# A change to a kernel

A Trainium2 kernel in Tile for eight cores. Each change is traced through the code before it is run; then its result is given, and at the end why.

## The reference

~~~python
import numpy as np
import jax
import jax.numpy as jnp
def _softmax(x, axis=-1):
    return jax.nn.softmax(x, axis=axis)
def _gelu(x):
    return jax.nn.gelu(x, approximate=True)
def _silu(x):
    return jax.nn.silu(x)
def _sigmoid(x):
    return jax.nn.sigmoid(x)
def _layernorm(x, axis=-1, eps=1e-05):
    m = jnp.mean(x, axis=axis, keepdims=True)
    v = jnp.var(x, axis=axis, keepdims=True)
    return (x - m) / jnp.sqrt(v + eps)
def _scatter_add(tgt, idx, src, axis=0):
    return tgt.at[idx].add(src)
def _segment_sum(src, seg, n):
    return jax.ops.segment_sum(src, seg, n)
kernel_name = 'mk_rec_standalone_d1_rec_r8_17ae1a'
def setup_float32(seed: int=0):
    np.random.seed(seed)
    _w = jnp.asarray
    def _rec_inputs():
        import jax
        import jax.numpy as jnp
        _rk = jax.random.key(0)
        r_x = -0.000104943 + 0.999951 * jax.random.normal(jax.random.fold_in(_rk, 1), (1024, 24, 1024), jnp.float32)
        return r_x
    r_x = _rec_inputs()
    def _L0_rec_setup():
        import jax, jax.numpy as jnp
        import numpy as np
        B = 1024
        T = 24
        S = 1024
        key = jax.random.key(0)
        k1, k2, k3, k4, k5 = jax.random.split(key, 5)
        x = jax.random.normal(k1, (B, T, S), dtype=jnp.float32)
        W1 = jax.random.normal(k2, (S, T), dtype=jnp.float32) * (1.0 / np.sqrt(T))
        b1 = jax.random.normal(k3, (S,), dtype=jnp.float32) * 0.01
        W2 = jax.random.normal(k4, (S, S), dtype=jnp.float32) * (1.0 / np.sqrt(S))
        b2 = jax.random.normal(k5, (S,), dtype=jnp.float32) * 0.01
        return {'x': x, 'W1': W1, 'b1': b1, 'W2': W2, 'b2': b2}
    _L0_rec_all = _L0_rec_setup()
    _L0_rec_in = {k: v for k, v in _L0_rec_all.items() if k in ('W1', 'b1', 'W2', 'b2')}
    del _L0_rec_all
    return {'r_x': r_x, 'L0_rec_W1': _L0_rec_in['W1'], 'L0_rec_b1': _L0_rec_in['b1'], 'L0_rec_W2': _L0_rec_in['W2'], 'L0_rec_b2': _L0_rec_in['b2']}
def reference_float32(r_x, L0_rec_W1, L0_rec_b1, L0_rec_W2, L0_rec_b2):
    import jax
    import jax.numpy as jnp
    def _L0_rec_ref(x, W1, b1, W2, b2):
        import jax, jax.numpy as jnp
        import numpy as np
        B = 1024
        T = 24
        S = 1024
        h = jax.nn.sigmoid(jnp.einsum('bts,st->bs', x, W1) + b1)
        return h @ W2.T + b2
    y = _L0_rec_ref(r_x, L0_rec_W1, L0_rec_b1, L0_rec_W2, L0_rec_b2)
    return y
_drawn_inputs = setup_float32
def setup_float32(seed=0):
    import zlib
    import numpy as np
    out = dict(_drawn_inputs(seed))
    spreads = {}
    factors = {'L0_rec_b1': 8.0, 'L0_rec_b2': 3.149}
    for name, (base, spread) in spreads.items():
        noise = np.random.default_rng([zlib.crc32(name.encode()), seed]).standard_normal(out[name].shape)
        drawn = base * np.exp(spread * noise) if base else spread * noise
        out[name] = jnp.asarray(drawn.astype(out[name].dtype))
    for name, factor in factors.items():
        out[name] = (out[name] * factor).astype(out[name].dtype)
    return out
def setup_inputs():
    return {k: jnp.asarray(v).astype(jnp.bfloat16) for k, v in setup_float32(0).items()}
def reference(**inputs):
    out = reference_float32(**{k: v.astype(jnp.float32) for k, v in inputs.items()})
    return jax.tree.map(lambda v: v.astype(jnp.bfloat16), out)
~~~

## The kernel

This version passes the check below.

~~~python
from concourse import bass, mybir
from concourse.libnrt import (
    PhysicalAddress,
    get_dma_mask_from_physical,
    logical_to_physical_core_id,
)
from concourse.masks import make_identity
DT = mybir.dt.bfloat16
F32 = mybir.dt.float32
ALU = mybir.AluOpType
ACTF = mybir.ActivationFunctionType
T, S, O = 24, 512, 1024
G, RB = 8, 32
TJ = 4
TH = T // TJ
NC_S = S // 128
NQ = 4
OQ = O // NQ
def input_shard_spec():
    return {
        "r_x": (("core_a", "core_b"), None, "hbm"),
        "L0_rec_W1": ("hbm", None),
        "L0_rec_b1": ("hbm",),
        "L0_rec_W2": (None, "hbm"),
    }
def kernel(tc, ins, outs):
    nc = tc.nc
    x, W1, b1, W2, b2 = (ins[k] for k in ("r_x", "L0_rec_W1", "L0_rec_b1", "L0_rec_W2", "L0_rec_b2"))
    out = outs[0]
    pid = nc.partition_id()
    with (
        tc.sbuf_pool(name="const", bufs=1) as cp,
        tc.sbuf_pool(name="xs", bufs=3) as xp,
        tc.sbuf_pool(name="work", bufs=2) as wp,
        tc.psum_pool(name="psw", bufs=2) as psw,
        tc.psum_pool(name="psz", bufs=2) as psz,
        tc.psum_pool(name="psy", bufs=2) as psy,
    ):
        w1s = cp.tile([128, NC_S, T], DT, name="w1s")
        b1s = cp.tile([NC_S, 128], DT, name="b1s")
        b2s = cp.tile([1, O], DT, name="b2s")
        w2s = cp.tile([128, 8, S], DT, name="w2s")
        nc.sync.dma_start(out=w1s[:], in_=W1[:, :].rearrange("(c p) t -> p c t", p=128))
        nc.scalar.dma_start(out=b1s[:], in_=b1[:].rearrange("(c p) -> c p", p=128))
        nc.scalar.dma_start(out=b2s[:], in_=b2[:].rearrange("(a o) -> a o", a=1))
        ident = cp.tile([128, 128], DT, name="ident")
        make_identity(nc, ident[:])
        mask = cp.tile([128, RB], DT, name="mask")
        nc.vector.memset(mask[:], 1.0)
        nc.gpsimd.affine_select(out=mask[:], in_=mask[:], compare_op=ALU.is_ge, fill=0.0, base=0,
                                pattern=[[-TJ, RB]], channel_multiplier=1)
        nc.gpsimd.affine_select(out=mask[:], in_=mask[:], compare_op=ALU.is_ge, fill=0.0, base=TJ - 1,
                                pattern=[[TJ, RB]], channel_multiplier=-1)
        sel = cp.tile([NC_S, NC_S, RB], DT, name="sel")
        nc.vector.memset(sel[:], 1.0)
        nc.gpsimd.affine_select(out=sel[:], in_=sel[:], compare_op=ALU.is_equal, fill=0.0, base=0,
                                pattern=[[-1, NC_S], [0, RB]], channel_multiplier=1)
        half = cp.tile([1, RB], DT, name="half")
        nc.vector.memset(half[:], 0.5)
        w1r = cp.tile([128, TH, S], DT, name="w1r")
        rep = cp.tile([T, TH, RB, TJ], DT, name="rep")
        nc.vector.memset(rep[:], 1.0)
        nc.gpsimd.affine_select(out=rep[:], in_=rep[:], compare_op=ALU.is_equal, fill=0.0, base=0,
                                pattern=[[-1, TH], [0, RB], [-TH, TJ]], channel_multiplier=1)
        pt1 = psw.tile([T, S], DT, name="pt")
        for c in range(NC_S):
            nc.tensor.transpose(pt1[:, c * 128:(c + 1) * 128], w1s[:, c, :], ident[:])
        w1t = cp.tile([T, S], DT, name="w1t")
        nc.scalar.copy(w1t[:], pt1[:])
        for th in range(TH):
            pw = psw.tile([128, S], F32, name="pw")
            nc.tensor.matmul(pw[:], lhsT=rep[:, th].rearrange("t b j -> t (b j)"), rhs=w1t[:], start=True, stop=True)
            if th % 2:
                nc.scalar.copy(w1r[:, th, :], pw[:])
            else:
                nc.vector.tensor_copy(w1r[:, th, :], pw[:])
        xs = x[:, :, :].rearrange("(g b) (j h) s -> g (b j) h s", b=RB, h=TH)
        w2t = cp.tile([128, NC_S, O], DT, name="w2t")
        ysb = cp.tile([128, G, OQ], DT, name="ysb")
        recv = cp.tile([128, 8, G, OQ], DT, name="recv")
        for g in range(G):
            xt = xp.tile([128, TH, S], DT, name="xt")
            nc.sync.dma_start(out=xt[:], in_=xs[g])
            if g == 0:
                nc.sync.dma_start(out=w2s[:], in_=W2[:, :].rearrange("(c p) s -> p c s", p=128))
                for c in range(NC_S):
                    pt = psw.tile([128, O], DT, name="pt")
                    for oc in range(8):
                        nc.tensor.transpose(pt[:, oc * 128:(oc + 1) * 128], w2s[:, oc, c * 128:(c + 1) * 128], ident[:])
                    nc.scalar.copy(w2t[:, c, :], pt[:])
            pz = psz.tile([128, NC_S, RB], F32, name="pz")
            nc.tensor.matmul(pz[:], lhsT=b1s[:], rhs=sel[:], start=True, stop=False)
            for h in range(0, TH, 3):
                nc.vector.tensor_tensor(out=xt[:, h:h + 3], in0=xt[:, h:h + 3], in1=w1r[:, h:h + 3], op=ALU.mult)
            for h in range(TH):
                for c in range(NC_S):
                    nc.tensor.matmul(pz[:, c, :], lhsT=xt[:, h, c * 128:(c + 1) * 128], rhs=mask[:],
                                     start=False, stop=(h == TH - 1 and c == NC_S - 1))
            ht = wp.tile([128, NC_S, RB], DT, name="ht")
            nc.scalar.activation(ht[:], pz[:], ACTF.Sigmoid)
            py = psy.tile([128, OQ], F32, name="py")
            for j in range(NQ):
                nc.tensor.matmul(py[32 * j:32 * j + 32, :], lhsT=half[:], rhs=b2s[:, j * OQ:(j + 1) * OQ],
                                 start=True, stop=False, tile_position=(0, 32 * j))
            for c in range(NC_S):
                for j in range(NQ):
                    nc.tensor.matmul(py[32 * j:32 * j + 32, :], lhsT=ht[:, c, :], rhs=w2t[:, c, j * OQ:(j + 1) * OQ],
                                     start=False, stop=(c == NC_S - 1), tile_position=(0, 32 * j))
            nc.vector.tensor_copy(ysb[:, g, :], py[:])
        with tc.collective(replica_groups=[list(range(8))], shared_outs=[recv[:]], sems=1) as cc:
            (arr,) = cc.sems
            for arm in tc.SwitchCoreId([mybir.EngineType.Pool]):
                rank = arm.logical % 8
                to = PhysicalAddress.from_phys(
                    logical_to_physical_core_id(arm.logical - rank, arm.node_id_4), node_id=arm.node_id_4)
                m = get_dma_mask_from_physical(arm.pa.phys, to.phys)
                cc.remote_dma(recv[:, rank], ysb[:], remote_sem=arr, pid=to.pnc, routing_id=to.rid, dma_engine_mask=m)
                if rank == 0:
                    cc.wait_inc(arr, 4 * 16 + 4 * 8, acquire=[recv[:]])
        osb = cp.tile([128, G, 4, OQ], DT, name="osb")
        with tc.If(pid == 0):
            ov = out[:, :].rearrange("(q g b) (j o) -> g j b q o", g=G, b=RB, j=NQ)
            for g in range(G):
                nc.vector.tensor_tensor(out=osb[:, g], in0=recv[:, 0::2, g], in1=recv[:, 1::2, g], op=ALU.add)
                for j in range(NQ):
                    eng = nc.sync if j % 2 == 0 else nc.scalar
                    eng.dma_start(out=ov[g, j], in_=osb[32 * j:32 * j + 32, g])
~~~

## The check

Each version is built for the chip and then run in the instruction-level simulator with its race detector on. The run must end, and the outputs must be finite and agree with the reference within bounds. A version can fail by a data race, a semaphore race, a deadlock, NaN or inf, wrong values, a read of memory that it has not written, or a refusal by the build. The simulator fills memory that was never written with NaN and refuses most reads of bytes that still belong to an earlier tile. Tile gives a tile its slot at its first write; tiles of one tag take their slots in the order in which the code first writes them, while other ready work may be reordered; a deadlock over slots is found when the kernel is built.

## Change 1, to the kernel above

~~~diff
--- before.py
+++ after.py
@@ -9,20 +9,18 @@
 F32 = mybir.dt.float32
 ALU = mybir.AluOpType
 ACTF = mybir.ActivationFunctionType
-T, S, O = 24, 512, 1024
-G, RB = 8, 32
-TJ = 4
+T, S, O = 24, 1024, 1024
+R = 128
+RB = 16
+TJ = 8
 TH = T // TJ
-NC_S = S // 128
+C = S // 128
 NQ = 4
 OQ = O // NQ
+GROUPS = [2, 2, 2, 1, 1]
+XBUFS = 4
 def input_shard_spec():
-    return {
-        "r_x": (("core_a", "core_b"), None, "hbm"),
-        "L0_rec_W1": ("hbm", None),
-        "L0_rec_b1": ("hbm",),
-        "L0_rec_W2": (None, "hbm"),
-    }
+    return {"r_x": (("core_a", "core_b", "hbm"), None, None)}
 def kernel(tc, ins, outs):
     nc = tc.nc
     x, W1, b1, W2, b2 = (ins[k] for k in ("r_x", "L0_rec_W1", "L0_rec_b1", "L0_rec_W2", "L0_rec_b2"))
@@ -30,98 +28,118 @@
     pid = nc.partition_id()
     with (
         tc.sbuf_pool(name="const", bufs=1) as cp,
-        tc.sbuf_pool(name="xs", bufs=3) as xp,
+        tc.sbuf_pool(name="xs", bufs=XBUFS) as xp,
         tc.sbuf_pool(name="work", bufs=2) as wp,
         tc.psum_pool(name="psw", bufs=2) as psw,
         tc.psum_pool(name="psz", bufs=2) as psz,
         tc.psum_pool(name="psy", bufs=2) as psy,
     ):
-        w1s = cp.tile([128, NC_S, T], DT, name="w1s")
-        b1s = cp.tile([NC_S, 128], DT, name="b1s")
+        w1s = cp.tile([128, C, T], DT, name="w1s")
+        b1s = cp.tile([C, 128], DT, name="b1s")
         b2s = cp.tile([1, O], DT, name="b2s")
-        w2s = cp.tile([128, 8, S], DT, name="w2s")
-        nc.sync.dma_start(out=w1s[:], in_=W1[:, :].rearrange("(c p) t -> p c t", p=128))
+        nc.sync.dma_start(out=w1s[:], in_=W1[:, :].rearrange("(p c) t -> p c t", c=C))
+        w2s = []
+        for k in range(4):
+            w = cp.tile([128, 2, S], DT, name=f"w2s{k}")
+            nc.sync.dma_start(out=w[:], in_=W2[256 * k:256 * k + 256, :].rearrange("(c p) s -> p c s", p=128))
+            w2s.append(w)
         nc.scalar.dma_start(out=b1s[:], in_=b1[:].rearrange("(c p) -> c p", p=128))
         nc.scalar.dma_start(out=b2s[:], in_=b2[:].rearrange("(a o) -> a o", a=1))
         ident = cp.tile([128, 128], DT, name="ident")
         make_identity(nc, ident[:])
+        rep = cp.tile([T, TH, RB, TJ], DT, name="rep")
+        nc.vector.memset(rep[:], 1.0)
+        nc.gpsimd.affine_select(out=rep[:], in_=rep[:], compare_op=ALU.is_equal, fill=0.0, base=0,
+                                pattern=[[-1, TH], [0, RB], [-TH, TJ]], channel_multiplier=1)
         mask = cp.tile([128, RB], DT, name="mask")
         nc.vector.memset(mask[:], 1.0)
         nc.gpsimd.affine_select(out=mask[:], in_=mask[:], compare_op=ALU.is_ge, fill=0.0, base=0,
                                 pattern=[[-TJ, RB]], channel_multiplier=1)
         nc.gpsimd.affine_select(out=mask[:], in_=mask[:], compare_op=ALU.is_ge, fill=0.0, base=TJ - 1,
                                 pattern=[[TJ, RB]], channel_multiplier=-1)
-        sel = cp.tile([NC_S, NC_S, RB], DT, name="sel")
+        sel = cp.tile([C, C, 32], DT, name="sel")
         nc.vector.memset(sel[:], 1.0)
         nc.gpsimd.affine_select(out=sel[:], in_=sel[:], compare_op=ALU.is_equal, fill=0.0, base=0,
-                                pattern=[[-1, NC_S], [0, RB]], channel_multiplier=1)
-        half = cp.tile([1, RB], DT, name="half")
-        nc.vector.memset(half[:], 0.5)
+                                pattern=[[-1, C], [0, 32]], channel_multiplier=1)
+        ones = cp.tile([1, 32], DT, name="ones")
+        nc.vector.memset(ones[:], 1.0)
         w1r = cp.tile([128, TH, S], DT, name="w1r")
-        rep = cp.tile([T, TH, RB, TJ], DT, name="rep")
-        nc.vector.memset(rep[:], 1.0)
-        nc.gpsimd.affine_select(out=rep[:], in_=rep[:], compare_op=ALU.is_equal, fill=0.0, base=0,
-                                pattern=[[-1, TH], [0, RB], [-TH, TJ]], channel_multiplier=1)
-        pt1 = psw.tile([T, S], DT, name="pt")
-        for c in range(NC_S):
-            nc.tensor.transpose(pt1[:, c * 128:(c + 1) * 128], w1s[:, c, :], ident[:])
-        w1t = cp.tile([T, S], DT, name="w1t")
-        nc.scalar.copy(w1t[:], pt1[:])
+        pt1 = psw.tile([T, C, 128], DT, name="pt")
+        for c in range(C):
+            nc.tensor.transpose(pt1[:, c, :], w1s[:, c, :], ident[:])
+        w1t = cp.tile([T, 128, C], DT, name="w1t")
+        nc.vector.tensor_copy(w1t[:].rearrange("t p c -> t c p"), pt1[:])
         for th in range(TH):
-            pw = psw.tile([128, S], F32, name="pw")
-            nc.tensor.matmul(pw[:], lhsT=rep[:, th].rearrange("t b j -> t (b j)"), rhs=w1t[:], start=True, stop=True)
-            if th % 2:
-                nc.scalar.copy(w1r[:, th, :], pw[:])
+            for hf in range(2):
+                pw = psw.tile([128, 512], F32, name="pw")
+                nc.tensor.matmul(pw[:], lhsT=rep[:, th].rearrange("t b j -> t (b j)"),
+                                 rhs=w1t[:].rearrange("t p c -> t (p c)")[:, 512 * hf:512 * hf + 512],
+                                 start=True, stop=True)
+                if hf:
+                    nc.scalar.copy(w1r[:, th, 512:], pw[:])
+                else:
+                    nc.vector.tensor_copy(w1r[:, th, :512], pw[:])
+        w2t = cp.tile([128, C, O], DT, name="w2t")
+        for oc in range(8):
+            pt = psw.tile([128, C, 128], DT, name="pt")
+            for c in range(C):
+                nc.tensor.transpose(pt[:, c, :], w2s[oc // 2][:, oc % 2, c * 128:(c + 1) * 128], ident[:])
+            if oc % 2:
+                nc.scalar.copy(w2t[:, :, oc * 128:oc * 128 + 128], pt[:])
             else:
-                nc.vector.tensor_copy(w1r[:, th, :], pw[:])
+                nc.vector.tensor_copy(w2t[:, :, oc * 128:oc * 128 + 128], pt[:])
         xs = x[:, :, :].rearrange("(g b) (j h) s -> g (b j) h s", b=RB, h=TH)
-        w2t = cp.tile([128, NC_S, O], DT, name="w2t")
-        ysb = cp.tile([128, G, OQ], DT, name="ysb")
-        recv = cp.tile([128, 8, G, OQ], DT, name="recv")
-        for g in range(G):
-            xt = xp.tile([128, TH, S], DT, name="xt")
-            nc.sync.dma_start(out=xt[:], in_=xs[g])
-            if g == 0:
-                nc.sync.dma_start(out=w2s[:], in_=W2[:, :].rearrange("(c p) s -> p c s", p=128))
-                for c in range(NC_S):
-                    pt = psw.tile([128, O], DT, name="pt")
-                    for oc in range(8):
-                        nc.tensor.transpose(pt[:, oc * 128:(oc + 1) * 128], w2s[:, oc, c * 128:(c + 1) * 128], ident[:])
-                    nc.scalar.copy(w2t[:, c, :], pt[:])
-            pz = psz.tile([128, NC_S, RB], F32, name="pz")
-            nc.tensor.matmul(pz[:], lhsT=b1s[:], rhs=sel[:], start=True, stop=False)
-            for h in range(0, TH, 3):
-                nc.vector.tensor_tensor(out=xt[:, h:h + 3], in0=xt[:, h:h + 3], in1=w1r[:, h:h + 3], op=ALU.mult)
-            for h in range(TH):
-                for c in range(NC_S):
-                    nc.tensor.matmul(pz[:, c, :], lhsT=xt[:, h, c * 128:(c + 1) * 128], rhs=mask[:],
-                                     start=False, stop=(h == TH - 1 and c == NC_S - 1))
-            ht = wp.tile([128, NC_S, RB], DT, name="ht")
+        ys, recvs = [], []
+        g = 0
+        for k, n in enumerate(GROUPS):
+            nr = n * RB
+            pz = psz.tile([128, C, nr], F32, name="pz")
+            nc.tensor.matmul(pz[:], lhsT=b1s[:], rhs=sel[:, :, :nr], start=True, stop=False)
+            for i in range(n):
+                xt = xp.tile([128, TH, S], DT, name="xt")
+                nc.sync.dma_start(out=xt[:], in_=xs[g])
+                g += 1
+                for h in range(TH):
+                    nc.vector.tensor_tensor(out=xt[:, h], in0=xt[:, h], in1=w1r[:, h], op=ALU.mult)
+                for h in range(TH):
+                    for c in range(C):
+                        nc.tensor.matmul(pz[:, c, i * RB:i * RB + RB], lhsT=xt[:, h, c * 128:(c + 1) * 128], rhs=mask[:],
+                                         start=False, stop=(i == n - 1 and h == TH - 1 and c == C - 1))
+            ht = wp.tile([128, C, nr], DT, name="ht")
             nc.scalar.activation(ht[:], pz[:], ACTF.Sigmoid)
             py = psy.tile([128, OQ], F32, name="py")
             for j in range(NQ):
-                nc.tensor.matmul(py[32 * j:32 * j + 32, :], lhsT=half[:], rhs=b2s[:, j * OQ:(j + 1) * OQ],
+                nc.tensor.matmul(py[32 * j:32 * j + nr, :], lhsT=ones[:, :nr], rhs=b2s[:, j * OQ:(j + 1) * OQ],
                                  start=True, stop=False, tile_position=(0, 32 * j))
-            for c in range(NC_S):
+            for c in range(C):
                 for j in range(NQ):
-                    nc.tensor.matmul(py[32 * j:32 * j + 32, :], lhsT=ht[:, c, :], rhs=w2t[:, c, j * OQ:(j + 1) * OQ],
-                                     start=False, stop=(c == NC_S - 1), tile_position=(0, 32 * j))
-            nc.vector.tensor_copy(ysb[:, g, :], py[:])
-        with tc.collective(replica_groups=[list(range(8))], shared_outs=[recv[:]], sems=1) as cc:
-            (arr,) = cc.sems
+                    nc.tensor.matmul(py[32 * j:32 * j + nr, :], lhsT=ht[:, c, :], rhs=w2t[:, c, j * OQ:(j + 1) * OQ],
+                                     start=False, stop=(c == C - 1), tile_position=(0, 32 * j))
+            y = cp.tile([128, OQ], DT, name=f"y{k}")
+            if nr == 32:
+                nc.scalar.copy(y[:], py[:])
+            else:
+                for j in range(NQ):
+                    eng = nc.scalar.copy if j % 2 else nc.vector.tensor_copy
+                    eng(y[32 * j:32 * j + nr], py[32 * j:32 * j + nr])
+            ys.append((y, nr))
+            recvs.append(cp.tile([128, 8, OQ], DT, name=f"recv{k}"))
+        with tc.collective(replica_groups=[list(range(8))], shared_outs=[r[:] for r in recvs], sems=len(GROUPS)) as cc:
             for arm in tc.SwitchCoreId([mybir.EngineType.Pool]):
                 rank = arm.logical % 8
                 to = PhysicalAddress.from_phys(
                     logical_to_physical_core_id(arm.logical - rank, arm.node_id_4), node_id=arm.node_id_4)
                 m = get_dma_mask_from_physical(arm.pa.phys, to.phys)
-                cc.remote_dma(recv[:, rank], ysb[:], remote_sem=arr, pid=to.pnc, routing_id=to.rid, dma_engine_mask=m)
+                for (y, nr), recv, sem in zip(ys, recvs, cc.sems):
+                    cc.remote_dma(recv[:, rank], y[:], remote_sem=sem, pid=to.pnc, routing_id=to.rid, dma_engine_mask=m)
                 if rank == 0:
-                    cc.wait_inc(arr, 4 * 16 + 4 * 8, acquire=[recv[:]])
-        osb = cp.tile([128, G, 4, OQ], DT, name="osb")
+                    for recv, sem in zip(recvs, cc.sems):
+                        cc.wait_inc(sem, 4 * 16 + 4 * 8, acquire=[recv[:]])
         with tc.If(pid == 0):
-            ov = out[:, :].rearrange("(q g b) (j o) -> g j b q o", g=G, b=RB, j=NQ)
-            for g in range(G):
-                nc.vector.tensor_tensor(out=osb[:, g], in0=recv[:, 0::2, g], in1=recv[:, 1::2, g], op=ALU.add)
+            ov = out[:, :].rearrange("(q r) (j o) -> j r q o", q=8, j=NQ)
+            r0 = 0
+            for (y, nr), recv in zip(ys, recvs):
                 for j in range(NQ):
                     eng = nc.sync if j % 2 == 0 else nc.scalar
-                    eng.dma_start(out=ov[g, j], in_=osb[32 * j:32 * j + 32, g])
+                    eng.dma_start(out=ov[j, r0:r0 + nr], in_=recv[32 * j:32 * j + nr])
+                r0 += nr
~~~

### Trace

1. The diff, in order.
 - Constants: S 512 to 1024, RB 32 to 16, TJ 4 to 8 (TH = 3), C = 8, `GROUPS = [2, 2, 2, 1, 1]`, `XBUFS = 4`.
 - Sharding: x by batch over all eight cores; W1, b1 and W2 whole.
 - Loads: `w1s` in "(p c)" order, W2 in four tiles `w2s0..3`.
 - `rep` moves up, `sel` becomes [8, 8, 32], `half` becomes `ones`.
 - W1 is transposed and spread in two 512-column halves (tags `pt`, `pw`).
 - `w2t` is built before the loop, by `oc`.
 - The main loop runs by group: `pz`, `xt`, `ht`, `py`, then `y{k}` and `recv{k}`.
 - The collective has five receives and five semaphores.
 - The sum over pairs goes; DMAs store straight from `recv`.

2. Do the shard order and ranks agree? The old code added `recv[:, 0::2]` and `recv[:, 1::2]`, so hbm was the low bit of the rank and (core_a, core_b) the rest. With `("core_a", "core_b", "hbm")`, rank q then holds rows 128q to 128q+127. `"(q r) (j o) -> j r q o"` with q=8 gives r=128 and places `recv[:, q]` there. Each core contracts the full S, so removing the addition and replacing 0.5 by 1.0 match.

3. W1: `w1s[p, c, t]` is W1[8p+c, t]. `pt1[t, c, p]` is its transpose, and the copy puts it at `w1t[t, p, c]`, flat index 8p+c. That is natural s order. For th=0, hf=0 the matmul reads columns 0..511; for th=2, hf=1, 512..1023. `rep` selects t = th + 3j, over partition 8b+j. x uses t = 3j + h on partition 8b+j, with merged stride 3·1024 (8·3072 = 24576, the b stride). The layouts agree.

4. PSUM space: `pt` is 8·128·2 = 2048 bytes and `pw` is 512·4 = 2048 bytes, one bank each. Two tags times two slots are four banks, `pz` (at most 1024 bytes) two, `py` (1024 bytes) two: eight. The Trainium skill's page "PSUM — Partial Sum Buffer" gives eight banks. It fits exactly.

5. W2: `w2s[oc // 2][:, oc % 2, ...]` has row 256(oc//2) + 128(oc%2) + p = 128·oc + p. At oc=0 it is rows 0..127; at oc=7, tile 3, rows 896..1023. The transpose lands at `pt[s, c, o]` and is copied to columns 128·oc of `w2t`. Every part is written before any y matmul that reads it, by Tile's tracked dependency.

6. Accumulation in `pz`: can the start flag leave a later column uncleared? `matmul(pz[:], lhsT=b1s[:], rhs=sel[:, :, :nr], start=True...)` covers all columns, 8·32 = 256 or 8·16 = 128. Its result is b1 in each chunk c. The following matmuls add at `i * RB`: 0..15 for i=0, 16..31 for i=1. The last stop is at i=n-1, h=2, c=7. `mask[p, r]` is 1 for 8r ≤ p ≤ 8r+7, summing the eight j values. The group is sound for every k.

7. `xt`: eight tiles of 3·1024·2 = 6144 bytes in four slots. g=4 takes slot 0 after its matmuls for g=0; these depend only on `pz`, allocated before, and on constants. No circle of slots shows. In-place multiply has equal shapes [128, 1024] in bf16 and same start partition.

8. `py`: for nr=32 each j fills partitions 32j..32j+31. For nr=16, k=3 and 4, each fills 32j..32j+15. The start flag clears by bank × quadrant, and j has its own quadrant, so no group clears another. `ht[:, c, :]` is [128, nr], a legal stationary operand. Evacuation at nr=16 goes in four pieces, alternating scalar and vector on one bank, which Tile serializes. No unwritten PSUM is read.

9. Who writes `y`? For k=0..2, `nc.scalar.copy(y[:], py[:])` writes all 128 partitions. For k=3 the lines are `eng(y[32 * j:32 * j + nr], py[32 * j:32 * j + nr])`: partitions 0..15, 32..47, 64..79 and 96..111. The other 64 partitions get no write: `y` is a new `cp` tile with its own name `y3`, with no memset. The same holds for `y4`.

10. What reads `y3`? `cc.remote_dma(recv[:, rank], y[:], ...)` takes `y[:]`, all 128 partitions, on every rank. So it reads partitions 16..31, 48..63, 80..95 and 112..127 that nothing has written, and the simulator holds NaN there. Does a later slice close it? The store uses `recv[32 * j:32 * j + nr]`, so the NaN rows never reach `out`. That protects the output values, but the source read itself stands, on every core and every schedule. `y3` and `y4` have their own tags, so these are never-written bytes and not an earlier tile's.

11. Semaphores: each of five has eight senders, one per rank, and one wait for 4·16 + 4·8 = 96. Rank 0 waits on all five and acquires each `recv`. Each increment belongs to one semaphore and one tile, so no wait can be met by another group's send. Masks are unchanged.

12. Stores: `ov[j, r0:r0 + nr]` is [nr, 8, 256] and so is the `recv` slice. r0 runs 0, 32, 64, 96, 112, ending at 128. No row is doubled or missed.

13. Weighing: arithmetic, banks, slots and semaphores all close. What remains is the full `y[:]` send of half-written `y3` and `y4`. It is certain to happen, and the check names a read of unwritten memory as a failure; the doubt is whether a copying DMA of those bytes is caught, since the values are discarded. The forecast is a failure by an unwritten read, with a real chance that the discarded rows go unnoticed.

Verdict before the run: it reads memory that it has not written, or goes out of bounds (chance of passing: 35 in 100).

### Result

The version read memory that it had not written, or went out of bounds.

~~~text
concourse.bass_interp.WorkerFailure: Worker process crashed during simulation: 8 (exit code 1)
Worker 8 raised RuntimeError: Attempt to read data for sbuf tensor y3_637 (id: 38) accessed memory that's partially uninitialized
~~~

## Trying a fix

Steps 9 and 10 found it: `y3_637` is the k=3 tile, and "partially uninitialized" is its 64 unwritten partitions under the `y[:]` send. `y4` has the same slip. A repair must fill them; a memset keeps one send and the count of 96.

~~~diff
--- before.py
+++ after.py
@@ -120,4 +120,5 @@
                 nc.scalar.copy(y[:], py[:])
             else:
+                nc.vector.memset(y[:], 0.0)
                 for j in range(NQ):
                     eng = nc.scalar.copy if j % 2 else nc.vector.tensor_copy
~~~

The memset writes all 128 partitions of `y3` and `y4`, and Tile orders the four overlapping copies after it, so the sums stay and the gaps hold zero. No tile, bank, send or count is added. Rows of zeros land in `recv3` and `recv4` but are never stored. The remaining risk is a second fault in the five-way collective or the stores, which this message could have hidden; it looks small. Chance of passing: 88 in 100.

The patched version passed the check.

The pass confirms that no read of unwritten bytes remains on the simulated run and that no second fault was hidden; the patched version was not run on a chip. The patch cures the fault: each byte of `y3` and `y4` that is sent now has a writer. It changes no value that a store reads. In each of the two short groups the four copies now wait for one memset. The words "A repair must fill them" were too strong: sending only the written slices is another place to mend, but with more sends and other counts.

## Why change 1 failed

The deciding rule is the stated check: a `cc.remote_dma` read of SBUF memory that the version has not written fails, whether or not its value is used later. Before the change `RB` was 32 for every `g`, so `nc.vector.tensor_copy(ysb[:, g, :], py[:])` wrote all 128 partitions before the send.

On a chip (not run) the code indicates no harm: the send would carry whatever bytes SBUF holds into `recv` rows that no store reads. Only the checker objects.

The trace in hindsight. The cause was reached. Step 9 listed the partitions written and step 10 set them against `y[:]` in the send; together they decided it. The result settles the doubt in step 13, "whether a copying DMA of those bytes is caught": it is, although the rows are discarded later.

Recounted: 8·128·2 = 2048 bytes, two tags times two slots plus two and two make eight banks, 4·16 + 4·8 = 96, 3·1024·2 = 6144, r0 ends at 128. Step 11's eight senders can be read from the arms, each of which sends once per semaphore; its total of 96 rests on the passing code's constant, since the amount that each sender adds is not printed. The patched version passed with that total unchanged.

To carry over. When groups of unequal size are staged in tiles of one full height, compare the partitions that the short group's copies write with the slice that the send reads; a later store of only the valid rows does not excuse the send.
